# A change to a kernel

A Trainium2 kernel in raw Bass. Each change is traced through the code before it is run; then its result is given, and at the end why.

## The inputs

The reference program's inputs, by name, type and shape:

~~~text
x: float32 [3125, 64]
src: int32 [100000]
dst: int32 [100000]
edge_attr_16: float32 [100000, 16]
edge_attr_32: float32 [100000, 32]
edge_type_3: int32 [100000]
node_type_2: int32 [3125]
L0_gnn_W1: float32 [2, 64, 64]
L0_gnn_b1: float32 [2, 64]
L0_gnn_W2: float32 [2, 64, 64]
L0_gnn_b2: float32 [2, 64]
L0_gnn_W3: float32 [2, 64, 64]
L0_gnn_b3: float32 [2, 64]
L0_gnn_W4: float32 [2, 64, 64]
L0_gnn_b4: float32 [2, 64]
L0_gnn_W5: float32 [3, 16, 64]
L0_gnn_b5: float32 [3, 64]
L1_gnn_We: float32 [32, 64]
L1_gnn_be: float32 [64]
L1_gnn_Wm: float32 [64, 64]
L1_gnn_bm: float32 [64]
~~~

## The kernel

This version passes the check below. Parts that the changes do not touch are left out, as marked.

~~~python
import concourse.bass as bass
from concourse import mybir
from contextlib import ExitStack
N_NODES = 3125
N_EDGES = 100000
C = 64
F0, F1 = 16, 32
T_EDGE = 3
P = 128
NP = 125
NT = N_NODES // NP
CH = 512
TILES = CH // P
# ... lines 14 to 26 stand in the diff
    f32, bf16, i32 = mybir.dt.float32, mybir.dt.bfloat16, mybir.dt.int32
    ALU, ACT, AX = mybir.AluOpType, mybir.ActivationFunctionType, mybir.AxisListType
    ctx = ExitStack()
    with ctx:
        def sb(name, shape, dt=f32):
            return ctx.enter_context(nc.sbuf_tensor(name, shape, dt))
        def pb(name, cols):
            return ctx.enter_context(nc.psum_tensor(name, [P, cols], f32))
        def sem(name):
            return ctx.enter_context(nc.semaphore(name))
        def sems(name):
            return [sem(f"{name}_{s}") for s in range(2)]
# ... lines 39 to 48 left out
        d_run1 = scratch("d_run1", [EP, 2 * C])
        d_max = scratch("d_max", [C * HALF, 1])
        ident = sb("ident", [P, P])
        half_sum = sb("half_sum", [P, 2])
        type_of_row = sb("type_of_row", [P, 1])
        ones = sb("ones", [NP, C])
        zeros = sb("zeros", [P, 1792])
        w_nodes = sb("w_nodes", [C + 1, 2, 4 * C])
# ... lines 57 to 63 stand in the diff
        x_sb = sb("x_sb", [NP, NT, C])
        H = sb("H", [NP, NT, 4 * C])
# ... lines 66 to 78 stand in the diff
        has_edges = sb("has_edges", [NP, NT])
        last = sb("last", [NP, NT])
        last_i = sb("last_i", [NP, NT], i32)
        tmp_n = sb("tmp_n", [NP, NT])
        first_i = sb("first_i", [NP, NT], i32)
        mid_i = sb("mid_i", [NP, 2], i32)
        mid = sb("mid", [NP, 2])
        mid_same = sb("mid_same", [NP, 1])
        cross = sb("cross", [NP, NT])
        not_cross = sb("not_cross", [NP, NT])
        fix = sb("fix", [16, C])
        mb_col = sb("mb_col", [NP, 1])
        lane_i = sb("lane_i", [C, 1], i32)
        lane = sb("lane", [C, 1])
# ... lines 93 to 105 stand in the diff
                 for r in rows0]
        types = [sb(f"types{s}", [P, CH], bf16) for s in range(2)]
        feat = [sb(f"feat{s}", [P, CH]) for s in range(2)]
        featm = [sb(f"featm{s}", [P, CH]) for s in range(2)]
        keep = [sb(f"keep{s}", [P, CH], bf16) for s in range(2)]
        inj = [sb(f"inj{s}", [P, TILES, 2 * C]) for s in range(2)]
# ... lines 112 to 115 left out
        prob_wide = [sb(f"prob_wide{s}", [P, TILES, 2, C]) for s in range(2)]
        msg = [sb(f"msg{s}", [P, CH]) for s in range(2)]
        run = [sb(f"run{s}", [P, CH]) for s in range(2)]
        score, diff, expo, prob = ([sb(f"{n}{s}", [P, TILES, 2, 1]) for s in range(2)] for n in ("score", "diff", "expo", "prob"))
        top, total, inv = ([sb(f"{n}{s}", [P, TILES, 2]) for s in range(2)] for n in ("top", "total", "inv"))
        stage0 = [sb(f"stage0_{s}", [P, TILES, 2 * C]) for s in range(2)]
# ... lines 122 to 133 stand in the diff
        std = sb("std", [NP, NT])
        rstd = sb("rstd", [NP, NT])
        got1 = H[:, :, 0:2 * C].rearrange("p i (q c) -> p i q c", q=2)
        cut1 = sb("cut1", [NP, 2, C])
        mx = sb("mx", [NP, 2, C])
# ... lines 139 to 147 stand in the diff
        q4 = [w[:, CH:2 * CH] for w in wide]
        p_inj, p_num, p_prob, p_out0 = bank
        p_m, p_out1 = bank[0:2], wide
# ... lines 151 to 159 stand in the diff
        s_chunks = sem("s_chunks")
        idx_in, got_rows, feat_in, keep_in, inj_in = sems("idx_in"), sems("got_rows"), sems("feat_in"), sems("keep_in"), sems("inj_in")
# ... lines 162 to 165 left out
        softmax_step = sems("softmax_step")
        wide_ready, probT, msg_ready = sems("wide_ready"), sems("probT"), sems("msg_ready")
# ... lines 168 to 175 stand in the diff
        shift_ready, y_ready = sems("shift_ready"), sems("y_ready")
        updown_ready, decay_ready, expm_ready = sems("updown_ready"), sems("decay_ready"), sems("expm_ready")
        mexp_ready, s_run, n_run, run1T, staged1, stored1, max_out = (sems("mexp_ready"), sems("s_run"), sems("n_run"),
                                                                     sems("run1T"), sems("staged1"), sems("stored1"), sems("max_out"))
# ... lines 180 to 187 stand in the diff
            return (c % 2, c // 2, c) if 0 <= c < CHUNKS else None
        def steps(eng, step, before, after, first=PEELED):
            for c in range(-before, first):
                step(lambda d: peeled(c + d))
            stop = CHUNKS - after - (CHUNKS - after) % 2
            with eng.Fori(first // 2, stop // 2) as i:
# ... lines 194 to 197 left out
        def wait(eng, semaphore, count):
            if not (isinstance(count, int) and count == 0):
# ... lines 200 to 207 stand in the diff
                sp.dma_start(w_nodes[0:C, :, a:b], t["W" + name].rearrange("t f h -> f t h")).then_inc(s_nodes, 16)
                sp.dma_start(w_nodes[C:C + 1, :, a:b], t["b" + name].rearrange("(a t) h -> a t h", a=1)).then_inc(s_nodes, 16)
            sp.dma_start(dst_i[:, :], t["dst"].rearrange("a b -> (a b)").rearrange("(p k) -> p k", p=P)).then_inc(s_edges, 16)
            sp.dma_start(prev_i[:, :], t["dst_prev"]).then_inc(s_edges, 16)
            sp.dma_start(type_i[:, :], t["etype"]).then_inc(s_edges, 16)
            sp.dma_start(ident[:, :], t["ident"]).then_inc(s_const, 16)
# ... lines 214 to 228 stand in the diff
                wait(sp, used_up[s], 16 * 2 * TILES * r)
                sp.dma_start(idx[s][:, :], t["src"][bass.ds(of_src, P), :]).then_inc(landed[s], 16)
            def load_features0(s, r, of_edge):
                wait(sp, masked[s], r)
                for h in range(2):
                    sp.dma_start(types[s][h * C:(h + 1) * C, :],
                                 d_type[:, bass.ds(of_edge[h], CH)].to_broadcast([C, CH])).then_inc(feat_in[s], 16)
                    sp.dma_start(feat[s][h * C:h * C + T_EDGE * F0, :],
                                 t["ea16x3T"][:, bass.ds(of_edge[h], CH)]).then_inc(feat_in[s], 16)
            def load_keep(s, r, of_edge):
                wait(sp, keep_copied[s], r)
                wait(sp, h3_ready[s], r)
                for h in range(2):
                    sp.dma_start(keep[s][h * C:(h + 1) * C, :],
                                 d_keep[:, bass.ds(of_edge[h], CH)].to_broadcast([C, CH])).then_inc(keep_in[s], 16)
            def load_inj(s, r, of_inj):
                wait(sp, injT[s], r)
                sp.dma_start(inj[s][:, :, :], d_inj[bass.ds(of_inj, 2 * CH), :]
# ... lines 247 to 261 stand in the diff
            sp.wait_ge(s_end, 1)
            sp.dma_start(start[1:NP, 0:1], end[0:NP - 1, NT - 1:NT]).then_inc(s_shift, 16)
# ... lines 264 to 278 left out
            sp.dma_start(cut0[:, :], d_run0[CUT_ROW:CUT_ROW + 1, :].to_broadcast([NP, C])).then_inc(s_cut0, 16)
            def load_features1(s, r, of_edge):
                wait(sp, z_ready[s], r)
                for h in range(2):
                    sp.dma_start(feat[s][h * C:h * C + F1, :],
                                 t["ea32T"][:, bass.ds(of_edge[h], CH)]).then_inc(feat1_in[s], 16)
# ... lines 285 to 291 left out
            for s in range(2):
                sp.wait_ge(got_rows[s], 16 * 2 * TILES * (CHUNKS // 2))
                sp.dma_start(idx[s][:, :], t["src"][s * P:(s + 1) * P, :]).then_inc(idx1_in[s], 16)
                load_features1(s, 0, [s * CH, s * CH + HALF])
                load_pen(s, 0, [s * CH, s * CH + HALF])
            for g in range(GROUPS):
                sp.wait_ge(s_x1, g + 1)
                sp.dma_start(d_x1.rearrange("(p i) c -> p i c", i=NT)[:, g * GT:(g + 1) * GT, :],
                             x1[:, g * GT:(g + 1) * GT, :]).then_inc(s_x1_out, 16)
            with sp.Fori(1, CHUNKS // 2) as i:
                for s in range(2):
                    of_src, _, of_edge = offsets(2 * i + s)
# ... lines 304 to 308 left out
            sp.dma_start(cut1[:, :, :], d_run1[CUT_ROW:CUT_ROW + 1, :].rearrange("a (q c) -> a q c", q=2).to_broadcast([NP, 2, C])).then_inc(s_cut1, 16)
            for g in range(GROUPS):
                sp.wait_ge(s_fin, g + 1)
                sp.dma_start(out.rearrange("(p i) c -> p i c", i=NT)[:, g * GT:(g + 1) * GT, :],
                             x1[:, g * GT:(g + 1) * GT, :]).then_inc(s_out, 16)
            sp.wait_ge(s_out, 16 * GROUPS)
        @block.gpsimd
# ... lines 316 to 325 stand in the diff
                pool.sem_inc(begun, 1)
                for j in range(2 * TILES):
                    pool.indirect_dma_start(out=dst[s][:, j % TILES, j // TILES, :], out_offset=None, in_=table,
                                            in_offset=bass.IndirectOffsetOnAxis(ap=idx[s][:, j:j + 1], axis=0)).then_inc(landed[s], 16)
# ... lines 330 to 333 left out
            pool.indirect_dma_start(out=fix[:, :], out_offset=None, in_=d_h3,
                                    in_offset=bass.IndirectOffsetOnAxis(ap=mid_i[0:16, 1:2], axis=0)).then_inc(s_fix, 16)
            pool.wait_ge(s_injzero, 16 * 28)
            pool.wait_ge(s_first_i, 1)
            for i in range(NT):
                pool.indirect_dma_start(out=d_inj, out_offset=bass.IndirectOffsetOnAxis(ap=first_i[:, i:i + 1], axis=0),
                                        in_=H[:, i, 3 * C:4 * C], in_offset=None).then_inc(s_inj, 16)
# ... lines 341 to 343 left out
            pool.wait_ge(s_last_i, 1)
            for s in range(2):
# ... lines 346 to 352 stand in the diff
            with pool.Fori(1, CHUNKS // 2) as i:
                for s in range(2):
# ... lines 355 to 358 left out
            pool.indirect_dma_start(out=max_ab[:, 1:2], out_offset=None, in_=d_max,
                                    in_offset=bass.IndirectOffsetOnAxis(ap=mb_i[:, 0:1], axis=0)).then_inc(s_mb, 16)
            for s in range(2):
# ... lines 362 to 374 stand in the diff
                act.activation(H[:, i, a:b], bank[n % 2][0:NP, 0:b - a], ACT.Copy).then_inc(s_sel, 1)
            def exponents(s, r, c):
                act.wait_ge(diff_ready[s], r + 1)
                act.activation(expo[s][:, :, :, :], diff[s][:, :, :, :], ACT.Exp).then_inc(exps_ready[s], 1)
            def widen(s, r, c):
                act.wait_ge(prob_ready[s], r + 1)
                wait(act, probT[s], r)
                act.activation(prob_wide[s][:, :, :, :], prob[s][:, :, :, :].to_broadcast([P, TILES, 2, C]),
# ... lines 383 to 390 left out
            def store0(s, r, c):
# ... lines 392 to 395 left out
                act.dma_start(d_run0[bass.ds(2 * CH * c, 2 * CH), :].rearrange("(p j h) c -> p j (h c)", j=TILES, h=2),
                              stage0[s][:, :, :]).then_inc(stored[s], 16)
            def step0(chunk):
                for work, d in ((exponents, -1), (copies, 0), (widen, -1), (store0, -2)):
# ... lines 400 to 412 stand in the diff
                act.wait_ge(relu_ready[s], r + 1)
                wait(act, mexp_ready[s], r)
                act.activation(m[s][:, :], relu[s][:, :], ACT.Copy, bias=EPS).then_inc(m_ready[s], 1)
            def decays(s, r, c):
# ... lines 417 to 421 left out
                act.activation(expm[s][:, :], down[s][:, :], ACT.Exp, scale=-1.0).then_inc(expm_ready[s], 1)
                act.activation(decay[s][:, :], up[s], ACT.Exp, scale=-1.0).then_inc(decay_ready[s], 1)
            def store_max(s, r, c):
                act.dma_start(d_max.rearrange("(c e) a -> c (e a)", c=C)[:, bass.ds(c * CH, CH)],
                              runmax[s][C:P, 1:CH + 1]).then_inc(max_out[s], 16)
            def store1(s, r, c):
# ... lines 428 to 430 left out
                for q in range(2):
                    act.activation(stage1[s][:, :, :, q, :], turned[:, :, q], ACT.Copy).then_inc(staged1[s], 1)
                act.wait_ge(staged1[s], 2 * r + 2)
                act.dma_start(d_run1[bass.ds(2 * CH * c, 2 * CH), :].rearrange("(p j h) c -> p (j h c)", j=TILES, h=2),
                              stage1[s][:, :, :, :, :].rearrange("p j h q c -> p (j h q c)")).then_inc(stored1[s], 16)
# ... lines 436 to 441 left out
            act.activation(wgt[:, :, :], dmx[:, :, :], ACT.Exp).then_inc(s_wgt, 1)
            for g in range(GROUPS):
                for i in range(g * GT, (g + 1) * GT):
                    act.wait_ge(s_fT, i + 1)
# ... lines 446 to 452 stand in the diff
            pe.wait_ge(s_typed, 2)
            for n in range(3 * NT):
                i, (a, b) = n % NT, W_ORDER[n // NT]
                if n >= 2:
                    pe.wait_ge(s_sel, n - 1)
                for k in range(2):
# ... lines 459 to 464 stand in the diff
            pe.wait_ge(s_weights, 16 * 10)
            pe.wait_ge(s_mb_i, 1)
            def project0(s, r, c):
                pe.wait_ge(masked[s], r + 1)
                wait(pe, prod_ready[s], r)
                pe.matmul(q4[s], w5[:, :], featm[s][:, :], start=True, stop=True)
                pe.wait_ge(got_rows[s], 16 * 2 * TILES * (r + 1))
                rows = [rows0[s][:, j, :, :].rearrange("p h c -> p (h c)") for j in range(TILES)]
                for j in range(TILES):
                    ins = pe.matmul(q4[s][:, j:CH:TILES], rows[j][:, 1:4 * C:2], ident[:, :], is_transpose=True,
                                    start=False, stop=True, skip_group_check=True)
                ins.then_inc(q4_ready[s], 1)
                wait(pe, q2_copied[s], r)
                pe.matmul(q2[s], w5[:, :], featm[s][:, :], start=True, stop=True)
                for j in range(TILES):
                    ins = pe.matmul(q2[s][:, j:CH:TILES], rows[j][:, 0:4 * C:2], ident[:, :], is_transpose=True,
                                    start=False, stop=True, skip_group_check=True)
                ins.then_inc(q2_ready[s], 1)
# ... lines 483 to 487 left out
                for j in range(TILES):
                    ins = pe.matmul(p_inj[:, j:CH:TILES], inj[s][:, j, :], ident[:, :], is_transpose=True,
                                    start=True, stop=True)
                ins.then_inc(injT[s], 1)
            def numerator(s, r, c):
# ... lines 493 to 495 left out
                for j in range(TILES):
                    ins = pe.matmul(p_num[:, 2 * j:2 * j + 2], prod[s][:, j:CH:TILES], half_sum[:, :], start=True, stop=True)
                ins.then_inc(num_ready[s], 1)
            def turn_prob(s, r, c):
# ... lines 500 to 502 left out
                for j in range(TILES):
                    ins = pe.matmul(p_prob[:, j:CH:TILES], prob_wide[s][:, j, :, :].rearrange("p h c -> p (h c)"), ident[:, :],
                                    is_transpose=True, start=True, stop=True)
                ins.then_inc(probT[s], 1)
            def turn_run(s, r, c):
# ... lines 508 to 510 left out
                for j in range(TILES):
                    ins = pe.matmul(p_out0[:, j * P:(j + 1) * P], run[s][:, j:CH:TILES], ident[:, :], is_transpose=True,
# ... lines 513 to 519 left out
            def project1(s, r, c):
# ... lines 521 to 523 left out
                pe.wait_ge(got1_rows[s], 16 * 2 * TILES * (r + 1))
                for j in range(TILES):
                    ins = pe.matmul(p_m[s][:, j:CH:TILES], rows1[s][:, j, :, :].rearrange("p h c -> p (h c)"), ident[:, :],
                                    is_transpose=True, start=False, stop=True, skip_group_check=True)
                ins.then_inc(z_ready[s], 1)
            def turn1(s, r, c):
                pe.wait_ge(n_run[s], r + 1)
                wait(pe, staged1[s], 2 * r)
                for j in range(TILES):
                    for q, src in enumerate((run_s[s], run_n[s])):
                        ins = pe.matmul(p_out1[s][:, (2 * j + q) * P:(2 * j + q + 1) * P], src[:, j:CH:TILES], ident[:, :],
                                        is_transpose=True, start=True, stop=True)
                ins.then_inc(run1T[s], 1)
# ... lines 537 to 542 left out
            for b in range(2):
                ins = pe.matmul(bank[2][0:NP, b * C:(b + 1) * C], max_ab_wide[:, b, :], ident[0:C, 0:C],
# ... lines 545 to 559 stand in the diff
            def then(ins):
                linked[0] += 1
                ins.then_inc(s_vec, 1)
                dve.wait_ge(s_vec, linked[0])
            def nodes_of(ap):
                return ap.unsqueeze(2).to_broadcast([NP, ap.shape[1], C])
            def channels_of(ap, tiles=NT):
                return ap.unsqueeze(1).to_broadcast([NP, tiles, C])
            def edge_row(edge):
# ... lines 569 to 598 stand in the diff
            dve.tensor_scalar(pen_r[:, :], dst_step[:, :], BIG, None, ALU.mult).then_inc(s_rowlists, 1)
            dve.tensor_copy(type_r[:, :], type_i[:, :]).then_inc(s_rowlists, 1)
            then(dve.tensor_copy(mid[:, :], mid_i[:, :]))
# ... lines 602 to 611 stand in the diff
            edge_row(last)
            dve.tensor_copy(last_i[:, :], tmp_n[:, :]).then_inc(s_last_i, 1)
            dve.wait_ge(s_last_i, 1)
            then(dve.scalar_tensor_tensor(tmp_n[:, :], last[:, :], float(-HALF), cross[:, :], ALU.add, ALU.mult))
            dve.tensor_reduce(mb_col[:, :], tmp_n[:, :], AX.X, ALU.add).then_inc(s_mbcol, 1)
            dve.wait_ge(s_mbcol, 1)
            dve.wait_ge(s_shift, 16)
            then(dve.tensor_tensor(has_edges[:, :], end[:, :], start[:, :], ALU.is_gt))
# ... lines 620 to 626 left out
            dve.tensor_tensor(mb_i[:, :], bank[2][0:C, 0:1], lane[:, :], ALU.add).then_inc(s_mb_i, 1)
# ... lines 628 to 631 left out
            def score_parts(s, r, c):
                dve.wait_ge(num_ready[s], r + 1)
                dve.tensor_scalar(score[s][:, :, :, :].rearrange("p j h a -> p (j h a)"), p_num[:, 0:2 * TILES], 0.25, None,
                                  ALU.mult).then_inc(score_ready[s], 1)
# ... lines 636 to 645 left out
            def products(s, r, c):
# ... lines 647 to 655 left out
                dve.tensor_tensor(prod[s][:, :], h3d[s][:, :], q4[s], ALU.mult).then_inc(prod_ready[s], 1)
            def probabilities(s, r, c):
                dve.wait_ge(exps_ready[s], r + 1)
                dve.tensor_reduce(total[s][:, :, :], expo[s][:, :, :, :], AX.X, ALU.add).then_inc(softmax_step[s], 1)
                dve.wait_ge(softmax_step[s], 3 * r + 2)
                dve.reciprocal(inv[s][:, :, :], total[s][:, :, :]).then_inc(softmax_step[s], 1)
                dve.wait_ge(softmax_step[s], 3 * r + 3)
                wait(dve, wide_ready[s], r)
                dve.tensor_tensor(prob[s][:, :, :, :], expo[s][:, :, :, :], inv[s][:, :, :].unsqueeze(3), ALU.mult).then_inc(prob_ready[s], 1)
            def message_sums(s, r, c):
                dve.wait_ge(probT[s], r + 1)
                dve.wait_ge(q2_copied[s], r + 1)
                dve.tensor_tensor(msg[s][:, :], p_prob[:, :], q2_sb[s][:, :], ALU.mult).then_inc(msg_ready[s], 1)
# ... lines 669 to 673 left out
                dve.tensor_tensor_scan(run[s][:, :], keep_late[s][:, :], msg[s][:, :], run[1 - s][:, CH - 1:CH],
                                       ALU.mult, ALU.add).then_inc(run_ready[s], 1)
            def step0(chunk):
                for work, d in ((score_parts, -1), (mask, 1), (products, 0), (probabilities, -1), (message_sums, -2)):
                    if chunk(d):
                        work(*chunk(d))
# ... lines 680 to 694 stand in the diff
                dve.memset(run_n[s][:, :], 0.0)
                then(dve.memset(runmax[s][:, :], 0.0))
# ... lines 697 to 711 stand in the diff
                wait(dve, max_out[s], 16 * r)
                if not first:
                    dve.wait_ge(max_ready[1 - s], 2 * (r + s))
                dve.tensor_copy(runmax[s][:, 0:1], runmax[1 - s][:, CH:CH + 1]).then_inc(max_ready[s], 1)
                dve.wait_ge(pen_in[s], 32 * (r + 1))
                dve.wait_ge(m_ready[s], r + 1)
                dve.tensor_tensor_scan(runmax[s][:, 1:CH + 1], keep[s][:, :], m[s][:, :], runmax[1 - s][:, CH:CH + 1],
                                       ALU.add, ALU.max).then_inc(max_ready[s], 1)
                dve.wait_ge(max_ready[s], 2 * r + 2)
                wait(dve, updown_ready[s], 2 * r)
                dve.tensor_tensor(y[s][:, :], runmax[s][:, 0:CH], keep[s][:, :], ALU.add).then_inc(shift_ready[s], 1)
                dve.wait_ge(shift_ready[s], r + 1)
                dve.tensor_tensor(y[s][:, :], m[s][:, :], y[s][:, :], ALU.subtract).then_inc(y_ready[s], 1)
            def sums(s, r, c):
                first = isinstance(c, int) and c == 0
                dve.wait_ge(expm_ready[s], r + 1)
                dve.tensor_tensor(mexp[s][:, :], m[s][:, :], expm[s][:, :], ALU.mult).then_inc(mexp_ready[s], 1)
# ... lines 729 to 732 left out
                dve.tensor_tensor_scan(run_s[s][:, :], decay[s][:, :], expm[s][:, :], run_s[1 - s][:, CH - 1:CH],
                                       ALU.mult, ALU.add).then_inc(s_run[s], 1)
# ... lines 735 to 737 left out
                dve.tensor_tensor_scan(run_n[s][:, :], decay[s][:, :], mexp[s][:, :], run_n[1 - s][:, CH - 1:CH],
                                       ALU.mult, ALU.add).then_inc(n_run[s], 1)
# ... lines 740 to 745 left out
            then(dve.tensor_copy(max_ab[:, 0:1], runmax[1][0:C, CH:CH + 1]))
            dve.tensor_copy(max_ab_wide[:, :, :], max_ab[:, :].unsqueeze(2).to_broadcast([C, 2, NP])).then_inc(s_maxwide, 1)
            dve.wait_ge(s_maxps, 1)
            then(dve.tensor_copy(mx[:, :, :], bank[2][0:NP, 0:2 * C].rearrange("p (q c) -> p q c", q=2)))
            then(dve.tensor_tensor(mm[:, :], mx[:, 0, :], mx[:, 1, :], ALU.max))
# ... lines 751 to 777 stand in the diff
    import numpy as np
    import concourse.bacc as bacc
    from concourse.bass_utils import run_bass_kernel_spmd as run
    def padded(a, value):
        return np.concatenate([np.asarray(a), np.full(EP - N_EDGES, value, np.int32)])
    def features(a):
        a = np.asarray(a).T
        return np.concatenate([a, np.zeros((a.shape[0], EP - N_EDGES), a.dtype)], axis=1)
    dst_p = padded(dst, N_NODES)
    src_p = padded(src, 0)
    row = np.arange(P) % C
    type_of_row = np.where(row < T_EDGE * F0, row // F0, np.where(row < T_EDGE * (F0 + 1), row - T_EDGE * F0, -1))
# ... lines 790 to 800 stand in the diff
        "W24": np.stack([L0_gnn_W2, L0_gnn_W4], axis=-1).reshape(2, C, 2 * C),
        "b24": np.stack([L0_gnn_b2, L0_gnn_b4], axis=-1).reshape(2, 2 * C),
        "W5": L0_gnn_W5, "b5": L0_gnn_b5,
        "We": L1_gnn_We, "be": np.asarray(L1_gnn_be).reshape(1, C),
        "Wm": L1_gnn_Wm, "bm": np.asarray(L1_gnn_bm).reshape(1, C),
        "ident": np.eye(P, dtype=np.float32),
        "half_sum": np.kron(np.eye(2), np.ones((C, 1))).astype(np.float32),
        "type_of_row": type_of_row.astype(np.float32).reshape(P, 1),
# ... lines 809 to 818 left out
~~~

## The check

Each version is built for the chip and then run in the instruction-level simulator with its race detector on. The run must end, and the outputs must be finite and agree with the reference within bounds. A version can fail by a data race, a semaphore race, a deadlock, NaN or inf, wrong values, a read of memory that it has not written, or a refusal by the build. The simulator fills memory that was never written with NaN and refuses most reads of bytes that still belong to an earlier tile.

## Change 1, to the kernel above

~~~diff
--- before.py
+++ after.py
@@ -14,13 +14,16 @@
 CHUNKS = 2 * -(-N_EDGES // (4 * CH))
 HALF = CHUNKS * CH
 EP = 2 * HALF
-ROWS = EP // P
+ROW = 256
+ROWS = EP // ROW
+PER_P = EP // P
 CUT_ROW = 2 * (HALF - 1)
 DUMP = EP
 EPS = 1e-7
 LN_EPS = 1e-5
 GROUPS = 5
 GT = NT // GROUPS
+NT_DVE = 12
 W_ORDER = ((C, 3 * C), (3 * C, 4 * C), (0, C))
 BIG = 1e30
 def gnn_program(nc, t, out):
@@ -57,7 +60,8 @@
         w5 = sb("w5", [P, P])
         we = sb("we", [P, P])
         wm = sb("wm", [C + 1, C])
-        xT = sb("xT", [C + 1, N_NODES])
+        late = sb("late", [NP, NT, 2, C])
+        xT = late[0:C + 1, :, :, :].rearrange("p i q c -> p (i q c)")[:, 0:N_NODES]
         typed = [sb(f"typed{k}", [NP, 2, NT, C]) for k in range(2)]
         x_typed = [b[0:C + 1, :, :, :].rearrange("p a i c -> p (a i c)")[:, 0:N_NODES]
                    for b in typed]
@@ -66,13 +70,14 @@
         node_i = sb("node_i", [NP, NT], i32)
         node = sb("node", [NP, NT])
         keys = sb("keys", [NP, ROWS], i32)
-        keys16 = sb("keys16", [NP, ROWS], mybir.dt.int16)
         full_rows = sb("full_rows", [NP, NT])
         row_i = sb("row_i", [NP, NT], i32)
-        found = sb("found", [NP, NT, P], i32)
-        ntype_i = found[0:C + 1, :, :].rearrange("p i k -> p (i k)")[:, 0:N_NODES]
-        le = sb("le", [NP, NT, P], bf16)
-        le_rows = [le[:, :, :].rearrange("p i k -> p (i k)")[:, k * ROWS:(k + 1) * ROWS] for k in range(4)]
+        block1 = sb("block1", [P, NT * ROW])
+        found = block1[0:NP, :].bitcast(i32).rearrange("p (i k) -> p i k", i=NT)
+        ntype_i = sb("ntype_i", [C + 1, N_NODES], i32)
+        le = [sb(f"le{k}", [NP, ROWS], bf16) for k in range(4)]
+        sign = [sb(f"sign{k}", [NP, ROWS], bf16) for k in range(2)]
+        node_half = sb("node_half", [NP, NT])
         in_row = sb("in_row", [NP, NT])
         end = sb("end", [NP, NT])
         start = sb("start", [NP, NT])
@@ -93,13 +98,13 @@
         mb_i = sb("mb_i", [C, 1], i32)
         max_ab = sb("max_ab", [C, 2])
         max_ab_wide = sb("max_ab_wide", [C, 2, NP])
-        dst_i = sb("dst_i", [P, ROWS], i32)
-        prev_i = sb("prev_i", [P, ROWS], i32)
-        type_i = sb("type_i", [P, ROWS], i32)
-        dst_step = sb("dst_step", [P, ROWS])
-        keep_r = sb("keep_r", [P, ROWS], bf16)
-        pen_r = sb("pen_r", [P, ROWS], bf16)
-        type_r = sb("type_r", [P, ROWS], bf16)
+        dst_i = sb("dst_i", [P, PER_P], i32)
+        prev_i = sb("prev_i", [P, PER_P], i32)
+        type_i = sb("type_i", [P, PER_P], i32)
+        dst_step = sb("dst_step", [P, PER_P])
+        keep_r = sb("keep_r", [P, PER_P], bf16)
+        pen_r = sb("pen_r", [P, PER_P], bf16)
+        type_r = sb("type_r", [P, PER_P], bf16)
         idx = [sb(f"idx{s}", [P, 2 * TILES], i32) for s in range(2)]
         rows0 = [sb(f"rows0_{s}", [P, TILES, 2, 2 * C]) for s in range(2)]
         rows1 = [r[:, :, :, :].rearrange("p j h c -> p (j h c)")[:, 0:TILES * 2 * C].rearrange("p (j h c) -> p j h c", j=TILES, h=2)
@@ -122,12 +127,17 @@
         relu, m, y, down, mexp = prod, h3d, q2_sb, msg, run
         up = [w[:, :, :, :].rearrange("p j h c -> p (j h c)") for w in prob_wide]
         decay = featm
-        expm = [sb(f"expm{s}", [P, CH]) for s in range(2)]
-        runmax = [sb(f"runmax{s}", [P, CH + 1]) for s in range(2)]
-        run_s = [sb(f"run_s{s}", [P, CH]) for s in range(2)]
-        run_n = [sb(f"run_n{s}", [P, CH]) for s in range(2)]
-        stage1 = [sb(f"stage1_{s}", [P, TILES, 2, 2, C]) for s in range(2)]
-        (acc, x1), (sq, got0) = ([b[:, a, :, :] for a in range(2)] for b in typed)
+        taken = [0]
+        def carve(cols):
+            taken[0] += cols
+            return block1[:, taken[0] - cols:taken[0]]
+        expm, run_s, run_n = ([carve(CH) for s in range(2)] for _ in range(3))
+        stage1 = [carve(TILES * 4 * C).rearrange("p (j h q c) -> p j h q c", j=TILES, h=2, q=2) for s in range(2)]
+        runmax = [carve(CH + 1) for s in range(2)]
+        acc, x1 = (typed[0][:, a, :, :] for a in range(2))
+        got0, across = typed[1][:, 0, :, :], typed[1][:, 1, :, :]
+        far_part = typed[1][:, :, :, :].rearrange("p a i c -> p (a i c)").rearrange("p (i q c) -> p i q c", q=2, c=C)
+        sq, centred = H[:, :, 2 * C:3 * C], H[:, :, 3 * C:4 * C]
         cut0 = sb("cut0", [NP, C])
         mean = sb("mean", [NP, NT])
         var = sb("var", [NP, NT])
@@ -139,9 +149,7 @@
         mm = sb("mm", [NP, C])
         dmx = sb("dmx", [NP, 2, C])
         wgt = sb("wgt", [NP, 2, C])
-        scale_b = found[:, :, 0:C].bitcast(f32)
         featsT = [sb(f"featsT{s}", [C + 1, NP]) for s in range(2)]
-        y_out = found[:, :, C:2 * C].bitcast(f32)
         wide = [pb(f"wide{s}", 2 * CH) for s in range(2)]
         bank = [pb(f"bank{b}", CH) for b in range(4)]
         q2 = [w[:, 0:CH] for w in wide]
@@ -151,9 +159,10 @@
         s_const, s_nodes, s_edges = sem("s_const"), sem("s_nodes"), sem("s_edges")
         s_wzero, s_weights, s_ones = sem("s_wzero"), sem("s_weights"), sem("s_ones")
         s_keys, s_iota, s_zeros = sem("s_keys"), sem("s_iota"), sem("s_zeros")
+        s_half, s_signs = sem("s_half"), sem("s_signs")
         s_typed, s_proj, s_sel = sem("s_typed"), sem("s_proj"), sem("s_sel")
         s_h24, s_h3, s_rowlists, s_lists = sem("s_h24"), sem("s_h3"), sem("s_rowlists"), sem("s_lists")
-        s_row_i, s_found, s_end, s_shift = sem("s_row_i"), sem("s_found"), sem("s_end"), sem("s_shift")
+        s_row_i, s_found, s_end, s_shift = sem("s_row_i"), [sem(f"s_found_{g}") for g in range(GROUPS)], sem("s_end"), sem("s_shift")
         s_first_i, s_last_i, s_injzero, s_inj = sem("s_first_i"), sem("s_last_i"), sem("s_injzero"), sem("s_inj")
         s_fix, s_fixed, s_mbcol, s_mbps, s_mb_i = sem("s_fix"), sem("s_fixed"), sem("s_mbcol"), sem("s_mbps"), sem("s_mb_i")
         s_vec = sem("s_vec")
@@ -168,8 +177,7 @@
         run_ready, runT, staged, stored = sems("run_ready"), sems("runT"), sems("staged"), sems("stored")
         s_cut0, s_square, s_squared, s_var, s_sqrt, s_x1, s_x1_out = (sem("s_cut0"), sem("s_square"), sem("s_squared"),
                                                                       sem("s_var"), sem("s_sqrt"), sem("s_x1"), sem("s_x1_out"))
-        s_got0 = [sem(f"s_got0_{g}") for g in range(GROUPS)]
-        s_got1 = [sem(f"s_got1_{g}") for g in range(GROUPS)]
+        s_got = [sem(f"s_got_{g}") for g in range(GROUPS)]
         idx1_in, got1_rows, feat1_in, pen_in = sems("idx1_in"), sems("got1_rows"), sems("feat1_in"), sems("pen_in")
         z_ready, relu_ready, m_ready = sems("z_ready"), sems("relu_ready"), sems("m_ready")
         max_ready = sems("max_ready")
@@ -180,8 +188,8 @@
         s_ones1 = sem("s_ones1")
         s_cut1, s_mb, s_maxwide, s_maxps, s_dmx, s_wgt = (sem("s_cut1"), sem("s_mb"), sem("s_maxwide"),
                                                                   sem("s_maxps"), sem("s_dmx"), sem("s_wgt"))
-        s_feats, s_fT, s_fTsb, s_y, s_ysum, s_fin, s_out = (sem("s_feats"), sem("s_fT"), sem("s_fTsb"), sem("s_y"),
-                                                           sem("s_ysum"), sem("s_fin"), sem("s_out"))
+        s_feats, s_fT, s_fTsb, s_y, s_fin, s_out = (sem("s_feats"), sem("s_fT"), sem("s_fTsb"), sem("s_y"),
+                                                       sem("s_fin"), sem("s_out"))
         block = ctx.enter_context(nc.Block())
         PEELED = 4
         def peeled(c):
@@ -200,8 +208,8 @@
                 eng.wait_ge(semaphore, count)
         @block.sync
         def _(sp):
-            sp.dma_start(ntype_i, t["node_type"].to_broadcast([C + 1, N_NODES])).then_inc(s_nodes, 16)
-            sp.dma_start(xT[0:C, :], t["xT"]).then_inc(s_nodes, 16)
+            sp.dma_start(ntype_i[:, :], t["node_type"].to_broadcast([C + 1, N_NODES])).then_inc(s_nodes, 16)
+            sp.dma_start(xT[0:C], t["xT"]).then_inc(s_nodes, 16)
             sp.dma_start(keys[:, :], t["keys"].to_broadcast([NP, ROWS])).then_inc(s_keys, 16)
             sp.dma_start(mid_i[:, :], t["mid"].to_broadcast([NP, 2])).then_inc(s_keys, 16)
             for name, a, b in (("24", C, 3 * C), ("3", 3 * C, 4 * C), ("1", 0, C)):
@@ -214,15 +222,6 @@
             sp.dma_start(half_sum[:, :], t["half_sum"]).then_inc(s_const, 16)
             sp.dma_start(type_of_row[:, :], t["type_of_row"]).then_inc(s_const, 16)
             sp.dma_start(x_sb[:, :, :], t["x"].rearrange("(p i) c -> p i c", i=NT)).then_inc(s_const, 16)
-            sp.wait_ge(s_wzero, 2)
-            for h in range(2):
-                b = h * C
-                sp.dma_start(w5[b:b + T_EDGE * F0, b:b + C], t["W5"].rearrange("t f h -> (t f) h")).then_inc(s_weights, 16)
-                sp.dma_start(w5[b + T_EDGE * F0:b + T_EDGE * (F0 + 1), b:b + C], t["b5"]).then_inc(s_weights, 16)
-                sp.dma_start(we[b:b + F1, b:b + C], t["We"]).then_inc(s_weights, 16)
-                sp.dma_start(we[b + F1:b + F1 + 1, b:b + C], t["be"]).then_inc(s_weights, 16)
-            sp.dma_start(wm[0:C, :], t["Wm"]).then_inc(s_weights, 16)
-            sp.dma_start(wm[C:C + 1, :], t["bm"]).then_inc(s_weights, 16)
             def offsets(c):
                 return sp.snap(c * P), sp.snap(c * (2 * CH)), [sp.snap(c * CH), sp.snap(c * CH + HALF)]
             def load_src(s, r, of_src, used_up, landed):
@@ -247,15 +246,26 @@
                              .rearrange("(p j h) c -> p j (h c)", j=TILES, h=2)).then_inc(inj_in[s], 16)
             for s in range(2):
                 load_src(s, 0, s * P, got_rows, idx_in)
+            sp.wait_ge(s_wzero, 2)
+            for h in range(2):
+                b = h * C
+                sp.dma_start(w5[b:b + T_EDGE * F0, b:b + C], t["W5"].rearrange("t f h -> (t f) h")).then_inc(s_weights, 16)
+                sp.dma_start(w5[b + T_EDGE * F0:b + T_EDGE * (F0 + 1), b:b + C], t["b5"]).then_inc(s_weights, 16)
             sp.wait_ge(s_sel, NT)
             sp.dma_start(d_h24.rearrange("(p i) c -> p i c", i=NT), H[:, :, C:3 * C]).then_inc(s_h24, 16)
             sp.wait_ge(s_rowlists, 3)
             for dst, src in ((d_keep, keep_r), (d_pen, pen_r), (d_type, type_r)):
                 sp.dma_start(dst.rearrange("a (p b) -> (a p) b", p=P), src[:, :]).then_inc(s_lists, 16)
+            for h in range(2):
+                b = h * C
+                sp.dma_start(we[b:b + F1, b:b + C], t["We"]).then_inc(s_weights, 16)
+                sp.dma_start(we[b + F1:b + F1 + 1, b:b + C], t["be"]).then_inc(s_weights, 16)
+            sp.dma_start(wm[0:C, :], t["Wm"]).then_inc(s_weights, 16)
+            sp.dma_start(wm[C:C + 1, :], t["bm"]).then_inc(s_weights, 16)
             sp.wait_ge(s_sel, 2 * NT)
             sp.dma_start(d_h3.rearrange("(p i) c -> p i c", i=NT), H[:, :, 3 * C:4 * C]).then_inc(s_h3, 16)
             sp.wait_ge(s_lists, 48)
-            sp.wait_ge(s_ones, 1)
+            sp.wait_ge(s_ones, 5)
             for s in range(2):
                 load_features0(s, 0, [s * CH, s * CH + HALF])
                 load_keep(s, 0, [s * CH, s * CH + HALF])
@@ -316,10 +326,16 @@
         def _(pool):
             pool.iota(node_i[:, :], pattern=[[1, NT]], base=0, channel_multiplier=NT).then_inc(s_iota, 1)
             pool.iota(lane_i[:, :], pattern=[[0, 1]], base=0, channel_multiplier=HALF).then_inc(s_iota, 1)
+            pool.memset(w5[:, :], 0.0).then_inc(s_wzero, 1)
+            pool.memset(we[:, :], 0.0).then_inc(s_wzero, 1)
+            for s in range(2):
+                pool.memset(featsT[s][C:C + 1, :], 1.0).then_inc(s_ones, 1)
+                pool.memset(feat[s][:, :], 1.0).then_inc(s_ones, 1)
+            pool.memset(ones[:, :], 1.0).then_inc(s_ones, 1)
             pool.wait_ge(s_row_i, 1)
             for i in range(NT):
                 pool.indirect_dma_start(out=found[:, i, :], out_offset=None, in_=t["dst"],
-                                        in_offset=bass.IndirectOffsetOnAxis(ap=row_i[:, i:i + 1], axis=0)).then_inc(s_found, 16)
+                                        in_offset=bass.IndirectOffsetOnAxis(ap=row_i[:, i:i + 1], axis=0)).then_inc(s_found[i // GT], 16)
             def gather(s, r, begun, landed_idx, used_up, dst, table, landed):
                 pool.wait_ge(landed_idx[s], 16 * (r + 1))
                 wait(pool, used_up[s], r)
@@ -346,7 +362,7 @@
                 pool.wait_ge(stored[s], 16 * (CHUNKS // 2))
             for i in range(NT):
                 pool.indirect_dma_start(out=got0[:, i, :], out_offset=None, in_=d_run0,
-                                        in_offset=bass.IndirectOffsetOnAxis(ap=last_i[:, i:i + 1], axis=0)).then_inc(s_got0[i // GT], 16)
+                                        in_offset=bass.IndirectOffsetOnAxis(ap=last_i[:, i:i + 1], axis=0)).then_inc(s_got[i // GT], 16)
             pool.wait_ge(s_x1_out, 16 * GROUPS)
             for s in range(2):
                 gather(s, 0, s_chunks, idx1_in, z_ready, rows1, d_x1, got1_rows)
@@ -362,13 +378,20 @@
                 pool.wait_ge(stored1[s], 16 * (CHUNKS // 2))
             for i in range(NT):
                 pool.indirect_dma_start(out=H[:, i, 0:2 * C], out_offset=None, in_=d_run1,
-                                        in_offset=bass.IndirectOffsetOnAxis(ap=last_i[:, i:i + 1], axis=0)).then_inc(s_got1[i // GT], 16)
+                                        in_offset=bass.IndirectOffsetOnAxis(ap=last_i[:, i:i + 1], axis=0)).then_inc(s_got[i // GT], 16)
         @block.scalar
         def _(act):
             act.wait_ge(s_zeros, 1)
             flat = d_inj[0:EP, :].rearrange("(z p r) c -> z p (r c)", z=28, p=P)
             for z in range(28):
                 act.dma_start(flat[z], zeros[:, :]).then_inc(s_injzero, 16)
+            act.wait_ge(s_half, 1)
+            act.wait_ge(s_keys, 32)
+            for n, i in enumerate(range(NT_DVE, NT)):
+                if n >= 2:
+                    act.wait_ge(s_signs, n - 1)
+                act.activation(sign[n % 2][:, :], keys[:, :], ACT.Sign, bias=node_half[:, i:i + 1],
+                               accum_out=full_rows[:, i:i + 1]).then_inc(s_signs, 1)
             for n in range(3 * NT):
                 i, (a, b) = n % NT, W_ORDER[n // NT]
                 act.wait_ge(s_proj, n + 1)
@@ -400,13 +423,13 @@
                     if chunk(d):
                         work(*chunk(d))
             steps(act, step0, 0, 2)
-            def square_and_root(g, first, source):
+            def square_and_root(g, first):
                 act.wait_ge(s_square, first + g + 1)
-                act.activation(sq[:, g * GT:(g + 1) * GT, :], source[:, g * GT:(g + 1) * GT, :], ACT.Square).then_inc(s_squared, 1)
+                act.activation(sq[:, g * GT:(g + 1) * GT, :], centred[:, g * GT:(g + 1) * GT, :], ACT.Square).then_inc(s_squared, 1)
                 act.wait_ge(s_var, first + g + 1)
                 act.activation(std[:, g * GT:(g + 1) * GT], var[:, g * GT:(g + 1) * GT], ACT.Sqrt).then_inc(s_sqrt, 1)
             for g in range(GROUPS):
-                square_and_root(g, 0, acc)
+                square_and_root(g, 0)
             def messages(s, r, c):
                 act.wait_ge(z_ready[s], r + 1)
                 act.activation(relu[s][:, :], p_m[s][:, :], ACT.Relu).then_inc(relu_ready[s], 1)
@@ -446,7 +469,7 @@
                     if i >= 2:
                         act.wait_ge(s_y, i - 1)
                     act.activation(featsT[i % 2][0:C, :], bank[i % 2][0:C, 0:NP], ACT.Copy).then_inc(s_fTsb, 1)
-                square_and_root(g, GROUPS, y_out)
+                square_and_root(g, GROUPS)
         @block.tensor
         def _(pe):
             pe.wait_ge(s_nodes, 16 * 8)
@@ -459,6 +482,7 @@
                     ins = pe.matmul(bank[n % 2][0:NP, 0:b - a], x_typed[k][:, i:N_NODES:NT], w_nodes[:, k, a:b],
                                     start=(k == 0), stop=(k == 1))
                 ins.then_inc(s_proj, 1)
+            pe.wait_ge(s_ones, 5)
             pe.wait_ge(s_mbcol, 1)
             pe.matmul(bank[2][0:C, 0:1], ones[:, :], mb_col[:, :], start=True, stop=True).then_inc(s_mbps, 1)
             pe.wait_ge(s_const, 16 * 4)
@@ -545,15 +569,19 @@
                                 start=True, stop=True)
             ins.then_inc(s_maxps, 1)
             for i in range(NT):
-                pe.wait_ge(s_feats, i // GT + 1)
+                g = i // GT
+                pe.wait_ge(s_feats, g + 1)
                 if i >= 2:
                     pe.wait_ge(s_fTsb, i - 1)
                 pe.matmul(bank[i % 2][0:C, 0:NP], acc[:, i, :], ident[0:NP, 0:NP], is_transpose=True,
                           start=True, stop=True).then_inc(s_fT, 1)
+                if g >= 2:
+                    pe.wait_ge(s_square, GROUPS + g - 1)
+                at = slice(i % GT * C, (i % GT + 1) * C)
+                pe.matmul(wide[g % 2][0:NP, at], ident[0:NP, 0:NP], x1[:, i, :], start=True, stop=True)
                 pe.wait_ge(s_fTsb, i + 1)
-                if i >= 2:
-                    pe.wait_ge(s_ysum, i - 1)
-                pe.matmul(wide[i % 2][0:NP, 0:C], featsT[i % 2][:, :], wm[:, :], start=True, stop=True).then_inc(s_y, 1)
+                pe.matmul(wide[g % 2][0:NP, at], featsT[i % 2][:, :], wm[:, :], start=False, stop=True,
+                          skip_group_check=True).then_inc(s_y, 1)
         @block.vector
         def _(dve):
             linked = [0]
@@ -569,30 +597,25 @@
                 then(dve.tensor_scalar(in_row[:, :], edge[:, :], float(HALF), float(1 - 2 * HALF), ALU.is_ge, ALU.mult))
                 then(dve.scalar_tensor_tensor(tmp_n[:, :], edge[:, :], 2.0, in_row[:, :], ALU.mult, ALU.add))
             dve.memset(zeros[:, :], 0.0).then_inc(s_zeros, 1)
-            then(dve.memset(xT[C:C + 1, :], 1.0))
-            dve.wait_ge(s_nodes, 16 * 8)
-            for k in range(2):
-                dve.scalar_tensor_tensor(x_typed[k][:, :], ntype_i, float(k), xT[:, :], ALU.is_equal, ALU.mult).then_inc(s_typed, 1)
-            dve.wait_ge(s_typed, 2)
             dve.wait_ge(s_iota, 2)
             dve.tensor_copy(lane[:, :], lane_i[:, :])
             then(dve.tensor_copy(node[:, :], node_i[:, :]))
+            dve.tensor_scalar(node_half[:, :], node[:, :], -1.0, -0.5, ALU.mult, ALU.add).then_inc(s_half, 1)
+            then(dve.memset(xT[C:C + 1], 1.0))
+            dve.wait_ge(s_nodes, 16 * 8)
+            for k in range(2):
+                dve.scalar_tensor_tensor(x_typed[k], ntype_i[:, :], float(k), xT, ALU.is_equal, ALU.mult).then_inc(s_typed, 1)
             dve.wait_ge(s_keys, 32)
-            then(dve.tensor_copy(keys16[:, :], keys[:, :]))
-            for i in range(NT):
-                ins = dve.tensor_scalar(le_rows[i % 4], keys16[:, :], node[:, i:i + 1], 0.0, ALU.is_le, ALU.add,
+            for i in range(NT_DVE):
+                ins = dve.tensor_scalar(le[i % 4][:, :], keys[:, :], node[:, i:i + 1], 0.0, ALU.is_le, ALU.add,
                                         accum_out=full_rows[:, i:i + 1])
-                if i % 4 == 3 or i == NT - 1:
+                if i % 4 == 3:
                     then(ins)
+            then(dve.memset(mb_col[:, :], 0.0))
+            dve.wait_ge(s_signs, NT - NT_DVE)
+            then(dve.tensor_scalar(full_rows[:, NT_DVE:NT], full_rows[:, NT_DVE:NT], -0.5, ROWS / 2, ALU.mult, ALU.add))
             dve.tensor_copy(row_i[:, :], full_rows[:, :]).then_inc(s_row_i, 1)
-            dve.memset(w5[:, :], 0.0).then_inc(s_wzero, 1)
-            dve.memset(we[:, :], 0.0).then_inc(s_wzero, 1)
-            dve.memset(start[:, :], 0.0)
-            for s in range(2):
-                dve.memset(featsT[s][C:C + 1, :], 1.0)
-                dve.memset(feat[s][:, :], 1.0)
-            then(dve.memset(ones[:, :], 1.0))
-            dve.memset(mb_col[:, :], 0.0).then_inc(s_ones, 1)
+            then(dve.memset(start[:, :], 0.0))
             dve.wait_ge(s_edges, 48)
             dve.tensor_tensor(keep_r[:, :], dst_i[:, :], prev_i[:, :], ALU.is_equal).then_inc(s_rowlists, 1)
             then(dve.tensor_tensor(dst_step[:, :], prev_i[:, :], dst_i[:, :], ALU.subtract))
@@ -602,10 +625,13 @@
             then(dve.tensor_tensor(mid_same[:, :], mid[:, 0:1], mid[:, 1:2], ALU.is_equal))
             then(dve.tensor_scalar(cross[:, :], node[:, :], mid[:, 1:2], mid_same[:, :], ALU.is_equal, ALU.mult))
             then(dve.tensor_scalar(not_cross[:, :], cross[:, :], -1.0, 1.0, ALU.mult, ALU.add))
-            dve.wait_ge(s_found, 16 * NT)
-            then(dve.tensor_tensor(le[:, :, :], found[:, :, :], node[:, :].unsqueeze(2).to_broadcast([NP, NT, P]), ALU.is_le))
-            then(dve.tensor_reduce(in_row[:, :], le[:, :, :], AX.X, ALU.add))
-            dve.scalar_tensor_tensor(end[:, :], full_rows[:, :], float(P), in_row[:, :], ALU.mult, ALU.add).then_inc(s_end, 1)
+            for i in range(NT):
+                dve.wait_ge(s_found[i // GT], 16 * GT)
+                ins = dve.tensor_scalar(le[i % 4][:, 0:ROW], found[:, i, :], node[:, i:i + 1], 0.0, ALU.is_le, ALU.add,
+                                        accum_out=in_row[:, i:i + 1])
+                if i % 4 == 3 or i == NT - 1:
+                    then(ins)
+            dve.scalar_tensor_tensor(end[:, :], full_rows[:, :], float(ROW), in_row[:, :], ALU.mult, ALU.add).then_inc(s_end, 1)
             dve.wait_ge(s_end, 1)
             then(dve.tensor_copy(start[:, 1:NT], end[:, 0:NT - 1]))
             then(dve.tensor_scalar(last[:, :], end[:, :], -1.0, 0.0, ALU.add, ALU.max))
@@ -680,15 +706,15 @@
             steps(dve, step0, 1, 2)
             def layer_norm(src, g, first):
                 at = slice(g * GT, (g + 1) * GT)
-                then(dve.tensor_reduce(mean[:, at], src[:, at, :], AX.X, ALU.add))
+                then(dve.tensor_reduce(mean[:, at], src, AX.X, ALU.add))
                 then(dve.tensor_scalar(mean[:, at], mean[:, at], 1.0 / C, None, ALU.mult))
-                dve.tensor_tensor(src[:, at, :], src[:, at, :], nodes_of(mean[:, at]), ALU.subtract).then_inc(s_square, 1)
+                dve.tensor_tensor(centred[:, at, :], src, nodes_of(mean[:, at]), ALU.subtract).then_inc(s_square, 1)
                 dve.wait_ge(s_squared, first + g + 1)
                 then(dve.tensor_reduce(var[:, at], sq[:, at, :], AX.X, ALU.add))
                 dve.tensor_scalar(var[:, at], var[:, at], 1.0 / C, LN_EPS, ALU.mult, ALU.add).then_inc(s_var, 1)
                 dve.wait_ge(s_sqrt, first + g + 1)
                 then(dve.reciprocal(rstd[:, at], std[:, at]))
-                return dve.tensor_tensor(x1[:, at, :], src[:, at, :], nodes_of(rstd[:, at]), ALU.mult)
+                return dve.tensor_tensor(x1[:, at, :], centred[:, at, :], nodes_of(rstd[:, at]), ALU.mult)
             for s in range(2):
                 dve.memset(feat[s][:, :], 1.0)
                 dve.memset(run_s[s][:, :], 0.0)
@@ -697,15 +723,15 @@
             dve.wait_ge(s_sel, 3 * NT)
             then(dve.tensor_tensor(acc[:, :, :], x_sb[:, :, :], H[:, :, 0:C], ALU.add))
             dve.wait_ge(s_cut0, 16)
-            then(dve.tensor_tensor(y_out, channels_of(cut0[:, :]), nodes_of(cross[:, :]), ALU.mult))
-            dve.tensor_tensor(acc[:, :, :], acc[:, :, :], y_out, ALU.add).then_inc(s_ones1, 1)
+            then(dve.tensor_tensor(across, channels_of(cut0[:, :]), nodes_of(cross[:, :]), ALU.mult))
+            dve.tensor_tensor(acc[:, :, :], acc[:, :, :], across, ALU.add).then_inc(s_ones1, 1)
             dve.wait_ge(s_ones1, 1)
             for g in range(GROUPS):
                 at = slice(g * GT, (g + 1) * GT)
-                dve.wait_ge(s_got0[g], 16 * GT)
+                dve.wait_ge(s_got[g], 16 * GT)
                 then(dve.tensor_tensor(got0[:, at, :], got0[:, at, :], nodes_of(has_edges[:, at]), ALU.mult))
                 then(dve.tensor_tensor(acc[:, at, :], acc[:, at, :], got0[:, at, :], ALU.add))
-                layer_norm(acc, g, 0).then_inc(s_x1, 1)
+                layer_norm(acc[:, at, :], g, 0).then_inc(s_x1, 1)
             dve.wait_ge(s_x1, GROUPS)
             def maxima(s, r, c):
                 first = isinstance(c, int) and c == 0
@@ -751,27 +777,29 @@
             dve.tensor_tensor(dmx[:, :, :], mx[:, :, :], mm[:, :].unsqueeze(1).to_broadcast([NP, 2, C]), ALU.subtract).then_inc(s_dmx, 1)
             dve.wait_ge(s_wgt, 1)
             dve.wait_ge(s_cut1, 16)
-            then(dve.tensor_tensor(scale_b, channels_of(wgt[:, 1, :]), nodes_of(cross[:, :]), ALU.mult))
-            then(dve.tensor_tensor(scale_b, scale_b, nodes_of(not_cross[:, :]), ALU.add))
+            then(dve.tensor_tensor(late[:, :, 0, :], channels_of(wgt[:, 1, :]), nodes_of(cross[:, :]), ALU.mult))
+            then(dve.tensor_tensor(late[:, :, 0, :], late[:, :, 0, :], nodes_of(not_cross[:, :]), ALU.add))
+            then(dve.tensor_tensor(late[:, :, 1, :], late[:, :, 0, :], nodes_of(has_edges[:, :]), ALU.mult))
             then(dve.tensor_tensor(cut1[:, :, :], cut1[:, :, :], wgt[:, 0:1, :].to_broadcast([NP, 2, C]), ALU.mult))
-            for q, part in ((0, acc), (1, got0)):
-                then(dve.tensor_tensor(part[:, :, :], channels_of(cut1[:, q, :]), nodes_of(cross[:, :]), ALU.mult))
+            for q in range(2):
+                then(dve.tensor_tensor(far_part[:, :, q, :], channels_of(cut1[:, q, :]), nodes_of(cross[:, :]), ALU.mult))
+            def features_of(g):
+                at = slice(g * GT, (g + 1) * GT)
+                dve.wait_ge(s_got[g], 2 * 16 * GT)
+                then(dve.tensor_tensor(got1[:, at, :, :], got1[:, at, :, :], late[:, at, :, :], ALU.mult))
+                then(dve.tensor_tensor(got1[:, at, :, :], got1[:, at, :, :], far_part[:, at, :, :], ALU.add))
+                then(dve.reciprocal(acc[:, at, :], got1[:, at, 0, :]))
+                then(dve.tensor_tensor(acc[:, at, :], got1[:, at, 1, :], acc[:, at, :], ALU.mult))
+                dve.tensor_tensor(acc[:, at, :], x1[:, at, :], acc[:, at, :], ALU.add).then_inc(s_feats, 1)
+            def normalised(g):
+                dve.wait_ge(s_y, (g + 1) * GT)
+                ins = layer_norm(wide[g % 2][0:NP, 0:GT * C].rearrange("p (i c) -> p i c", c=C), g, GROUPS)
+                ins.then_inc(s_fin, 1)
             for g in range(GROUPS):
-                at = slice(g * GT, (g + 1) * GT)
-                dve.wait_ge(s_got1[g], 16 * GT)
-                for q, part in ((0, acc), (1, got0)):
-                    then(dve.tensor_tensor(got1[:, at, q, :], got1[:, at, q, :], scale_b[:, at, :], ALU.mult))
-                    then(dve.tensor_tensor(part[:, at, :], got1[:, at, q, :], part[:, at, :], ALU.add))
-                then(dve.reciprocal(acc[:, at, :], acc[:, at, :]))
-                then(dve.tensor_tensor(got0[:, at, :], got0[:, at, :], acc[:, at, :], ALU.mult))
-                then(dve.tensor_tensor(got0[:, at, :], got0[:, at, :], nodes_of(has_edges[:, at]), ALU.mult))
-                dve.tensor_tensor(acc[:, at, :], x1[:, at, :], got0[:, at, :], ALU.add).then_inc(s_feats, 1)
-            for g in range(GROUPS):
-                for i in range(g * GT, (g + 1) * GT):
-                    dve.wait_ge(s_y, i + 1)
-                    dve.tensor_tensor(y_out[:, i, :], wide[i % 2][0:NP, 0:C], x1[:, i, :], ALU.add).then_inc(s_ysum, 1)
-                dve.wait_ge(s_ysum, (g + 1) * GT)
-                layer_norm(y_out, g, GROUPS).then_inc(s_fin, 1)
+                features_of(g)
+                if g >= 1:
+                    normalised(g - 1)
+            normalised(GROUPS - 1)
 def kernel(x, src, dst, edge_attr_16, edge_attr_32, edge_type_3, node_type_2,
            L0_gnn_W1, L0_gnn_b1, L0_gnn_W2, L0_gnn_b2, L0_gnn_W3, L0_gnn_b3, L0_gnn_W4, L0_gnn_b4,
            L0_gnn_W5, L0_gnn_b5, L1_gnn_We, L1_gnn_be, L1_gnn_Wm, L1_gnn_bm):
@@ -790,11 +818,11 @@
     arrays = {
         "x": x, "xT": np.asarray(x).T,
         "src": src_p.reshape(2, CHUNKS, P, TILES).transpose(1, 2, 0, 3).reshape(CHUNKS * P, 2 * TILES),
-        "dst": dst_p.reshape(ROWS, P),
-        "dst_prev": np.concatenate([np.full(1, -1, np.int32), dst_p[:-1]]).reshape(P, ROWS),
-        "keys": dst_p[P - 1::P].reshape(1, ROWS),
+        "dst": dst_p.reshape(ROWS, ROW),
+        "dst_prev": np.concatenate([np.full(1, -1, np.int32), dst_p[:-1]]).reshape(P, PER_P),
+        "keys": dst_p[ROW - 1::ROW].reshape(1, ROWS),
         "mid": dst_p[HALF - 1:HALF + 1].reshape(1, 2),
-        "etype": padded(edge_type_3, 0).reshape(P, ROWS),
+        "etype": padded(edge_type_3, 0).reshape(P, PER_P),
         "node_type": np.asarray(node_type_2).reshape(1, N_NODES),
         "ea16x3T": np.concatenate([features(edge_attr_16)] * T_EDGE), "ea32T": features(edge_attr_32),
         "W1": L0_gnn_W1, "b1": L0_gnn_b1, "W3": L0_gnn_W3, "b3": L0_gnn_b3,
~~~

### Trace

1. Hunks in order.
- Constants: `CHUNKS` = 98, `HALF` = 50176, `EP` = 100352, so `ROWS` = 392, `PER_P` = 784, `NT_DVE` = 12.
- `xT` becomes a view of `late`.
- `found` lies in `block1` (6400 words); `ntype_i`, `le[0..3]`, `sign[0..1]`, `node_half` are own tensors; `keys16` goes.
- Edge lists sized by `PER_P`.
- `expm`, `run_s`, `run_n`, `stage1`, `runmax` carved from `block1`; `got0`, `across`, `far_part` in `typed[1]`; `sq`, `centred` in `H[:, :, 2C:4C]`.
- `scale_b`, `y_out` removed.
- Semaphores: `s_half`, `s_signs`, five `s_found`, merged `s_got`, no `s_ysum`.
- SP: weight loads moved; `s_ones` wait becomes 5.
- Pool: seven memsets, new semaphores on gathers.
- ACT: 13 `Sign` activations; `Square` reads `centred`.
- PE: `s_ones` wait; identity matmul plus `wm` matmul into `wide[g % 2]`.
- DVE: setup reordered, per-node count loops, `layer_norm` on views, `features_of`, `normalised`.
- Host: `dst`, `keys` reshaped by 256.

2. Space. Per partition: `late` +300, `keys` -1568, `keys16` -1568, `found` to `block1` +12800, `ntype_i` +12500, `le` -3264, `sign` +1568, `node_half` +100, carved tensors -24584. Net -3716 bytes. Semaphores: +4 +2 -5 -1 = 0. The carve takes 6·512 + 2·1024 + 2·513 = 6146 of 6400 words, each start a multiple of 4 bytes.

3. Row counts. `node_half` = -node - 0.5, so `Sign` gives +1 where key > node and -1 where key ≤ node, never 0. The sum is gt - le with gt + le = 392, and `-0.5 * sum + ROWS / 2` = le. For sum = -392 this is 392, for +392 it is 0. Can `row_i` reach 392? The last key is padding, 3125 > 3124, so the maximum is at most 391, inside `dst` of 392 rows. `end = full_rows * 256 + in_row` matches the new row length. The Trainium skill, "ScalarE: Activation LUTs", lists sign among the functions and allows a per-partition bias and an accumulator output; on an int32 input it does not say.

4. Ordering of the counts. ACT waits `s_half` 1 and `s_keys` 32. Trip n = 2 waits `s_signs` ≥ 1 before reusing `sign[0]`; n = 12 waits 11, which covers n = 10. ACT writes `full_rows` columns 12 to 24, DVE columns 0 to 11: disjoint bytes. DVE links at i = 3, 7, 11, then `dve.wait_ge(s_signs, NT - NT_DVE)` = 13 precedes the rescale, and a `then` precedes the copy to `row_i`. Is there a cycle? ACT needs only `s_zeros`, `s_half`, `s_keys`; DVE raises the first two before any wait on ACT. None forms.

5. The int32 inputs `keys` and `found` to `tensor_scalar` with `accum_out`. The Trainium skill, "DVE: scalar operands, raw-bit mode, write accounting and state across instructions", says the accumulator-reading instruction rejects int32 tensors. The accumulator targets here, `full_rows` and `in_row`, are fp32, and `le` is bf16, so that instruction touches no int32 tensor.

6. The `found` loop. Group g receives 5 DMAs, 80 in all, on `s_found[g]`; DVE waits the full 80. `le[i % 4][:, 0:256]` fits in 392 columns, with links at i = 3, ..., 23 and 24 before `end` reads `in_row`. The later memsets of `run_s`, `run_n`, `runmax` over the same bytes come on DVE after those links; ACT's writes of `expm` and `stage1` follow DVE signals of the second layer.

7. Removed `dve.wait_ge(s_typed, 2)`. It separated the reads of `ntype_i` from the gathers into `found`, which no longer alias. PE still waits `s_typed` 2. `xT[C:C + 1]` is memset under `then` and `xT[0:C]` arrives under `s_nodes` 128. `late` is overwritten only after `s_wgt`, which descends from PE's waits.

8. Moved memsets. `sp.wait_ge(s_wzero, 2)` stands before the `w5` loads and so before the later `we` loads. `s_weights` still totals 4 + 4 + 2 = 10 DMAs against `16 * 10`. `s_ones` gets 2 + 2 + 1 = 5; SP waits 5 before loading `feat`, PE waits 5 before reading `ones` and, later, `featsT[C]`. `mb_col` and `start` now have their memsets under `then`. Every first read has its writer.

9. `H` reuse. `centred` and `sq` overwrite columns that the `d_h24`, `d_h3` and `d_inj` DMAs read. The waits on `s_h24`, `s_h3`, `s_inj` lie in lines left out; the first write of `centred` follows `s_got[0]` 80, hence `stored` of all 98 chunks, which consume those tables. The second gather writes `H[:, i, 0:2C]`, disjoint from both. In `layer_norm`, ACT reads `centred` after `s_square`, DVE reads `sq` after `s_squared`.

10. Merged `s_got`. The first wait is 80, the second 160. Could second-round increments meet the first wait? Those gathers come after `pool.wait_ge(s_x1_out, 80)`, which needs `s_x1` 5, raised after all five first waits. They cannot.

11. Final values. `late[..0..]` = scale, `late[..1..]` = scale·`has_edges`. By `enumerate((run_s[s], run_n[s]))`, q = 0 is the denominator and q = 1 the numerator. `far_part` fills all of `typed[1]` (25·2·64), after `got0` and `across` are dead. The old code masked the far numerator too; it is nonzero only where `cross` = 1, a node with edges on both sides of the cut, so the result agrees. A node without edges gets the same denominator as before and a zero numerator.

12. PSUM accumulation. For i in a group, `at` runs 0:64 up to 256:320, inside the first bank of `wide[g % 2]`. The Trainium skill, "PSUM — Partial Sum Buffer", states that a first matmul clears the bank's bits but not its data, and that matmuls complete in program order. Per i the identity matmul clears, writes `x1` and sets its columns; the `wm` matmul adds there. The transpose between them targets `bank[i % 2]`, another bank. The next i clears bits only; finished columns stay readable. The sum `x1 + y` is right.

13. Bank sharing. `normalised(g)` waits `s_y` 5(g+1), then reads `wide[g % 2]` while PE writes the other tensor. For g = 2 PE waits `s_square` 6, raised by the last PSUM read of `normalised(0)`; g = 4 waits 8, from `normalised(2)`. ACT's earlier reads as `p_out1` precede `stored1`, the gathers and `s_feats`. `x1[g]` is rewritten after `s_y`, so after PE's read; each DVE instruction has one PSUM input.

14. Progress. PE group 0 needs `s_feats` 1; ACT copies i = 0 to 4, then waits `s_square` 6. DVE runs `features_of(1)`, then `normalised(0)` on `s_y` 5, which PE reaches with those copies. PE at i = 5 waits `s_fTsb` 6 until ACT leaves `square_and_root(0)`. The last group ends with `s_y` 25, `s_fin` 5.

15. No fault follows from the printed lines. The riskiest new access is PE's reuse of `wide[g % 2]`, closed by `pe.wait_ge(s_square, GROUPS + g - 1)`. What remains open is the builder's acceptance of int32 inputs on the counting instructions. The version is expected to pass.

Verdict before the run: it passes the check (chance of passing: 77 in 100).

### Result

The version failed with a data race.

~~~text
RaceCondition: Serialization hazard (Pool instruction with Q7 core 4 writing SBUF partitions 64-79 then Pool instruction with Q7 core 0 writing SBUF partitions 64-79): the earlier instruction is Pool instruction #9 and engine Pool is only synchronized with Pool instructions through #4 when the current instruction issues; two Q7 cores both reading, or both writing, the same 16 SBUF partitions at the same time can corrupt data and hang the Pool engine (seen on trn2 hardware). Make the Pool engine wait for the earlier instruction's completion before it issues the current one.
Earlier instruction:
I-313 :  PL Memset out=[dt.float32@we_set:[[128, 128], [1, 128]]] mode=Const constant=0  update:S[s_wzero]++1
Current instruction:
I-314 :  PL Memset out=[dt.float32@featsT0_set+8000:[[125, 1], [1, 125]]] mode=Const constant=1065353216  update:S[s_ones]++1
~~~

## Trying a fix

The message pairs two Pool memsets. #9, I-313, fills all 128 partitions of `we`, so Q7 core 4 writes partitions 64-79. I-314 fills `featsT[0][C:C + 1, :]`; cores are counted from the operand's start partition, 64, so core 0 writes there. Pool is synchronized only through #4, and both memsets merely increment semaphores. The change set this off by moving the `featsT` memsets from DVE to Pool. The same clash follows between each `featsT` row and the full-height `feat` and `ones` memsets, and exists with the `iota` of `node_i`. A repair must have all full-height writes complete before either row starts, and both rows complete before later Pool work. Grouping the two rows last, between waits, covers every pair and keeps the work on Pool.

~~~diff
--- before.py
+++ after.py
@@ -330,7 +330,12 @@
             pool.memset(we[:, :], 0.0).then_inc(s_wzero, 1)
             for s in range(2):
-                pool.memset(featsT[s][C:C + 1, :], 1.0).then_inc(s_ones, 1)
                 pool.memset(feat[s][:, :], 1.0).then_inc(s_ones, 1)
             pool.memset(ones[:, :], 1.0).then_inc(s_ones, 1)
+            pool.wait_ge(s_iota, 2)
+            pool.wait_ge(s_wzero, 2)
+            pool.wait_ge(s_ones, 3)
+            for s in range(2):
+                pool.memset(featsT[s][C:C + 1, :], 1.0).then_inc(s_ones, 1)
+            pool.wait_ge(s_ones, 5)
             pool.wait_ge(s_row_i, 1)
             for i in range(NT):
~~~

The waits at 2, 2 and 3 cover both iotas and all five full-height memsets before core 0 writes partition 64. The two rows use the same core, and the wait at 5 separates them from later Pool work. `s_ones` still totals 5, so SP and PE keep their counts; its last two increments follow Pool's wait at 3. No wait depends on another engine, so no cycle forms. A second fault in the large rearrangement, hidden by this early stop, remains the main risk. Chance of passing: 77 in 100.

The patched version passed the check.

The run confirms the patch. It cures the fault and gives up the overlap between the two rows and Pool's earlier instructions. "A repair must have" is too strong: the two memsets back on DVE would also avoid the Q7 cores. "full-height" does not fit `ones`, which has 125 partitions. No run tested `pool.wait_ge(s_iota, 2)` or `pool.wait_ge(s_ones, 5)` alone; the patched version was not run on a chip.

## Why change 1 failed

The rule that decides the case comes from the message: two Q7 cores must not both read, or both write, the same 16 partitions unsynchronized, even in different tensors. The Trainium skill, "GPSIMD Engine Reference", adds that consecutive Pool instructions are no barrier between cores. In the passing kernel these memsets ran on DVE, so no Q7 core was involved. The message reports possible corruption and hangs on trn2 hardware, and a chip was not run.

The trace in hindsight. Step 8 went wrong. It counted "`s_ones` gets 2 + 2 + 1 = 5" and closed with "Every first read has its writer." The counts hold, but the step checked only the consumers on other engines. It left out whether back-to-back Pool memsets into different tensors need an order among themselves.

The block shows seven memsets with no `pool.wait_ge` among them. Five start at partition 0 and two at partition 64. That mismatch, with the rule that Pool instructions do not order the cores, called for asking which core serves each.

Step 15's "No fault follows from the printed lines" is therefore false, and it ranked the wrong access as riskiest. Step 12 misplaces the transpose: for each i it stands before the identity matmul, not between that and the `wm` matmul. It writes another bank, so the step's conclusion holds. The trace named no second fault, and the patched version showed none.

To carry over. When instructions move to Pool, list the start partition and range of each pair with no wait between them, not only of neighbours. A write starting at partition 64 beside one that covers 64-79 from partition 0 is flagged even when the tensors differ.
